# Moving the layer-norm statistics of the last batch of groups 3 to 7 from the Vector engine to the Scalar engine, with an earlier reload of its input slot

A Trainium2 kernel in raw Bass, reviewed for correctness before it was run.

## The reference

~~~python
import numpy as np
import jax
import jax.numpy as jnp
def _softmax(x, axis=-1):
    return jax.nn.softmax(x, axis=axis)
def _gelu(x):
    return jax.nn.gelu(x, approximate=True)
def _silu(x):
    return jax.nn.silu(x)
def _sigmoid(x):
    return jax.nn.sigmoid(x)
def _layernorm(x, axis=-1, eps=1e-05):
    m = jnp.mean(x, axis=axis, keepdims=True)
    v = jnp.var(x, axis=axis, keepdims=True)
    return (x - m) / jnp.sqrt(v + eps)
def _scatter_add(tgt, idx, src, axis=0):
    return tgt.at[idx].add(src)
def _segment_sum(src, seg, n):
    return jax.ops.segment_sum(src, seg, n)
kernel_name = 'mk_adj_preln_d1_adj_r2_b8da49'
def setup_inputs(seed: int=0):
    np.random.seed(seed)
    _w = jnp.asarray
    def _rec_inputs():
        import jax
        import jax.numpy as jnp
        _gk = jax.random.key(seed)
        x = 7.22e-05 + 1 * jax.random.normal(jax.random.fold_in(_gk, 1), (32, 256, 1024), jnp.float32)
        _w = (1.0 + jnp.arange(256, dtype=jnp.float32)) ** (-0.5)
        _w = _w / _w.mean()
        _pij = jnp.clip(0.0078125 * _w[:, None] * _w[None, :], 0.0, 1.0)
        _a = jax.random.uniform(jax.random.fold_in(_gk, 2), (256, 256)) < _pij
        _a = jnp.logical_or(_a, jnp.swapaxes(_a, -1, -2))
        _a = jnp.logical_or(_a, jnp.eye(256, dtype=bool))
        _af = _a.astype(jnp.float32)
        _af = _af * jax.random.uniform(jax.random.fold_in(_gk, 3), (256, 256), jnp.float32, 0.05, 0.0885215)
        adj = _af
        return (x, adj)
    x, adj = _rec_inputs()
    def _L0_gnn_setup():
        import jax, jax.numpy as jnp
        import numpy as np
        B, S, N = (8, 256, 1024)
        HID = 256
        K = 8
        def _construct_adj(x, k):
            Bn, Sn, Nn = x.shape
            fv = x.mean(axis=1)
            nf = fv / jnp.linalg.norm(fv, axis=1, keepdims=True)
            sim = nf[:, :, None] * nf[:, None, :]
            kk = min(k, Nn - 1)
            _, idx = jax.lax.top_k(sim, kk + 1)
            idx = idx[..., 1:]
            b_ix = jnp.arange(Bn)[:, None, None]
            r_ix = jnp.arange(Nn)[None, :, None]
            adj = jnp.zeros((Bn, Nn, Nn), x.dtype).at[b_ix, r_ix, idx].set(1.0)
            adj = jnp.maximum(adj, jnp.swapaxes(adj, 1, 2))
            d = jnp.arange(Nn)
            adj = adj.at[:, d, d].set(1.0)
            return adj
        def _gc(x, adj, W, b):
            deg = adj.sum(axis=2, keepdims=True)
            deg = jnp.where(deg == 0, jnp.ones_like(deg), deg)
            h = x @ W.T + b
            return jnp.einsum('bij,bjh->bih', adj / deg, h)
        key = jax.random.key(seed)
        k0, k1, k2 = jax.random.split(key, 3)
        x = jax.random.normal(k0, (B, S, N), jnp.float32)
        W1 = jax.random.normal(k1, (HID, S), jnp.float32) * 0.02
        b1 = jnp.zeros((HID,), jnp.float32)
        W2 = jax.random.normal(k2, (S, HID), jnp.float32) * 0.02
        b2 = jnp.zeros((S,), jnp.float32)
        return {'x': x, 'W1': W1, 'b1': b1, 'W2': W2, 'b2': b2}
    _L0_gnn_all = _L0_gnn_setup()
    _L0_gnn_in = {k: v for k, v in _L0_gnn_all.items() if k in ('b1', 'b2')}
    del _L0_gnn_all
    return {'x': x, 'adj': adj, 'L0_gnn_b1': _L0_gnn_in['b1'], 'L0_gnn_b2': _L0_gnn_in['b2']}
def reference(x, adj, L0_gnn_b1, L0_gnn_b2):
    import jax
    import jax.numpy as jnp
    def _L0_gnn_ref(x, W1, b1, W2, b2):
        import jax, jax.numpy as jnp
        import numpy as np
        B, S, N = (8, 256, 1024)
        HID = 256
        K = 8
        def _construct_adj(x, k):
            Bn, Sn, Nn = x.shape
            fv = x.mean(axis=1)
            nf = fv / jnp.linalg.norm(fv, axis=1, keepdims=True)
            sim = nf[:, :, None] * nf[:, None, :]
            kk = min(k, Nn - 1)
            _, idx = jax.lax.top_k(sim, kk + 1)
            idx = idx[..., 1:]
            b_ix = jnp.arange(Bn)[:, None, None]
            r_ix = jnp.arange(Nn)[None, :, None]
            adj = jnp.zeros((Bn, Nn, Nn), x.dtype).at[b_ix, r_ix, idx].set(1.0)
            adj = jnp.maximum(adj, jnp.swapaxes(adj, 1, 2))
            d = jnp.arange(Nn)
            adj = adj.at[:, d, d].set(1.0)
            return adj
        def _gc(x, adj, W, b):
            deg = adj.sum(axis=2, keepdims=True)
            deg = jnp.where(deg == 0, jnp.ones_like(deg), deg)
            h = x @ W.T + b
            return jnp.einsum('bij,bjh->bih', adj / deg, h)
        adj = _construct_adj(x, K)
        xr = jnp.swapaxes(x, 1, 2)
        h = jax.nn.relu(_gc(xr, adj, W1, b1))
        h = _gc(h, adj, W2, b2)
        return jnp.swapaxes(h, 1, 2)
    h = jnp.maximum(_layernorm(x, axis=-1), 0.0)
    x = x + _L0_gnn_ref(h, adj, L0_gnn_b1, adj, L0_gnn_b2)
    return x
_drawn_inputs = setup_inputs
def setup_inputs(seed=0):
    import zlib
    import numpy as np
    out = dict(_drawn_inputs(seed))
    spreads = {'L0_gnn_b1': (0.0, 0.555), 'L0_gnn_b2': (0.0, 0.1)}
    factors = {}
    for name, (base, spread) in spreads.items():
        noise = np.random.default_rng([zlib.crc32(name.encode()), seed]).standard_normal(out[name].shape)
        drawn = base * np.exp(spread * noise) if base else spread * noise
        out[name] = jnp.asarray(drawn.astype(out[name].dtype))
    for name, factor in factors.items():
        out[name] = (out[name] * factor).astype(out[name].dtype)
    return out
~~~

## The kernel before

This version passed the check below.

Parts that the change does not touch are left out, as marked.

~~~python
import concourse.bass as bass
from concourse import mybir
from concourse.alu_op_type import AluOpType as ALU
from contextlib import ExitStack
ACT = mybir.ActivationFunctionType
AX = mybir.AxisListType
F32 = mybir.dt.float32
F16 = mybir.dt.float16
BF16 = mybir.dt.bfloat16
U32 = mybir.dt.uint32
B, S, N = 32, 256, 1024
P = 128
KC = S // P
HALF = 512
NH = N // HALF
TOPK = 8
NC = 8
NU = TOPK
U0 = 1
DEG = float(TOPK + 1)
EPS = 1e-5
BIG = 2.0 ** 100
PAD = 8
TK = 9
LANES = 32
PARTS = 3
GB = P // LANES
SIZES = (4,) * 8
NG = len(SIZES)
FIRST = [sum(SIZES[:g]) for g in range(NG)]
GROUP = [g for g in range(NG) for _ in range(SIZES[g])]
LANE = [n - FIRST[GROUP[n]] for n in range(B)]
NX, NHL, NHF = 12, 10, 3
RB = 8
RG = 3
HMAX = 32.0
TINY = 2.0 ** -40
ROOM = 2.0 ** 14
CLASS_WANT = (1, -2, 0, -3)
UMARK = 16.0
def node_class_constants():
# ... lines 42 to 65 left out
    base[:, 32:64] = np.tile(const, GB)
    mine = (b[:, None] == np.arange(GB)).astype(np.float32)
    return np.concatenate([head, pick.reshape(P, -1), base, isu, mine], 1).astype(np.float32)
C_WANT, C_NEG1, C_NEG2, C_PLAIN, C_SHUT, C_PICK = 0, 1, 2, 3, 4, 5
C_BASE = C_PICK + 64
C_ISU = C_BASE + 96
C_MINE = C_ISU + GB
C_ALL = C_MINE + GB
def gnn_kernel(nc, x, adj_t, bias1, bias1_row, bias2_row, consts, out):
    x_v = x.rearrange("b (k p) n -> b p k n", p=P)
    out_v = out.rearrange("b (k p) n -> b p k n", p=P)
    with ExitStack() as ctx:
        def sb(name, shape, dt=F32):
            return ctx.enter_context(nc.sbuf_tensor(name, shape, dt))
        def sem(name):
            return ctx.enter_context(nc.semaphore(name))
        xs = sb("xs", [P, NX, KC, N])
        hl = sb("hl", [P, NHL, 2, KC, N], F16)
        hf = sb("hf", [P, NHF, N])
# ... lines 85 to 91 left out
        ones = sb("ones", [P, P], F32)
        ones_h = sb("ones_h", [P, P], F16)
        eps = sb("eps", [P, 1])
        spare = sb("spare", [P, 8])
        sc = sb("sc", [P, 12])
        bound = sb("bound", [P, 5])
        expo = sb("expo", [P, 3], U32)
        plain9 = sb("plain9", [P, 1])
        fv = sb("fv", [P, N + PAD])
        kind = sb("kind", [P, N], F16)
        onehot = sb("onehot", [P, 2, N], BF16)
        wa = onehot[:, 1].bitcast(F32).rearrange("p (k s) -> p k s", k=KC)
        top = sb("top", [P, 2, 8])
        idx = sb("idx", [P, 8], U32)
        count = sb("count", [P, 1])
        cr = sb("cr", [P, 96], F16)
        bn = sb("bn", [P, 2, KC, 2, 6])
        mv = sb("mv", [P, RB, KC, 2])
        std = sb("std", [P, RB, KC])
        nw = sb("nw", [P, 6, KC])
        r0 = sb("r0", [P, RB, KC])
        rstd = sb("rstd", [P, RB, KC])
        nbias = sb("nbias", [P, RB, KC])
        s_all = sb("s_all", [P, RG, GB, KC])
        gat = sb("gat", [P, GB, NU, 2, KC], F16)
        hu = sb("hu", [P, GB, KC, NU])
        s_t = sb("s_t", [P, GB, KC])
        s_u = sb("s_u", [P, GB, KC])
        nd = sb("nd", [P, 2, 96])
        rdeg = sb("rdeg", [P, 2, GB, NC])
        rdeg9 = sb("rdeg9", [P, 2, GB, NC])
        q1 = sb("q1", [P, KC, 64])
        q1u = sb("q1u", [P, KC, GB, NU])
        q1r = sb("q1r", [P, KC, GB, LANES])
        v1 = sb("v1", [P, 2, KC, 64])
        nv = sb("nv", [P, KC, GB, NC])
        pt = sb("pt", [P, 6, KC, GB])
        p2 = sb("p2", [P, KC, GB, NC])
        acc = sb("acc", [P, 2, NH, KC, GB])
        ka = sb("ka", [P, 2, KC, GB])
        yu = sb("yu", [P, KC, GB, NU])
# ... lines 133 to 144 left out
        ps = [ctx.enter_context(nc.psum_tensor(f"ps{i}", [P, KC, HALF], F32)) for i in range(3)]
        pf = ctx.enter_context(nc.psum_tensor("pf", [P, HALF], F32))
        pm = ctx.enter_context(nc.psum_tensor("pm", [P, HALF], F32))
        pm_n = pm[:, 0:96]
        pm_q = pm[:, 128:256].rearrange("p (m c) -> p m c", m=KC)
        pm_r = pm[:, 256:512]
        ps_w = ps[0][:, 0, 0:S]
        S_, S_I, S_9, S_9I, S_99, S_C2, S_81 = range(7)
        def scal(i):
            return sc[:, i:i + 1]
        x_in = [[sem(f"x_in{s}{k}") for k in range(KC)] for s in range(NX)]
        stored = [sem(f"stored{s}") for s in range(NX)]
        loaded = sem("loaded")
        const_ready = sem("const_ready")
        wabs = sem("wabs")
        wsum = sem("wsum")
        scale_step = sem("scale_step")
        scale_ready = sem("scale_ready")
        w_hi = sem("w_hi")
        w_ready = sem("w_ready")
        rows_ready = sem("rows_ready")
        stats_done = sem("stats_done")
        mv_done = sem("mv_done")
        std_ready = sem("std_ready")
        r0_ready = sem("r0_ready")
        newton = sem("newton")
        coef_ready = sem("coef_ready")
        h_ready = sem("h_ready")
        hi_ready = sem("hi_ready")
        lo_ready = sem("lo_ready")
        fv_ready = sem("fv_ready")
        fv_copied = sem("fv_copied")
        topk = sem("topk")
        idx_ready = sem("idx_ready")
        onehot_ready = sem("onehot_ready")
        count_ready = sem("count_ready")
        cr_ready = sem("cr_ready")
        n_ready = sem("n_ready")
        nd_ready = sem("nd_ready")
        rdeg_ready = sem("rdeg_ready")
        gathered = sem("gathered")
        hu_ready = sem("hu_ready")
# ... lines 187 to 209 left out
        lo2_ready = sem("lo2_ready")
        l2_ps = sem("l2_ps")
        done = sem("done")
        def batches(g):
            return range(FIRST[g], FIRST[g] + SIZES[g])
        def is_group(g):
            return 0 <= g < NG
        def is_batch(n):
            return 0 <= n < B
        def ends(g):
            if g < 0:
                return 0
            return FIRST[g] + SIZES[g] if g < NG else B
        def front(g, q):
            if g + 1 >= NG:
                return None
            n = max(ends(g + 1) - 1, 0) + q
            stop = max(ends(g + 2) - 1, 0) if g + 2 < NG else B
            return n if n < stop else None
        def unit(g, i):
            of = NH * SIZES[g]
            layer, u = (1, i) if i < of else (2, i - of)
            return layer, FIRST[g] + u // NH, u % NH
        def units(g, q):
            return [unit(g, i) for i in range(q * SIZES[g], (q + 1) * SIZES[g])] if is_group(g) else []
        def place(layer, n, half):
            g = GROUP[n]
            return 2 * NH * FIRST[g] + (layer - 1) * NH * SIZES[g] + NH * LANE[n] + half
        def unit_of_place(i):
            g = max(k for k in range(NG) if 2 * NH * FIRST[k] <= i)
            return unit(g, i - 2 * NH * FIRST[g])
        def means_bank(g, half):
            return pm if half == 1 and g < 2 else pf
        def hold(dve, s, value, column):
            dve.wait_ge(s, value)
            dve.memset(spare[:, column:column + 1], 0.0)
        block = ctx.enter_context(nc.Block())
        @block.sync
        def _(sp):
            def load(n):
                for k in range(KC):
                    sp.dma_start(xs[:, n % NX, k], x_v[n, :, k]).then_inc(x_in[n % NX][k], 16)
            for n in range(FIRST[1] + 1):
                load(n)
            for dst, src in ((wt[:], adj_t.rearrange("(k p) o -> p k o", p=P)), (cs[:], consts),
                             (b1[:], bias1), (b1r[:], bias1_row.to_broadcast([P, S])),
                             (b2r[:], bias2_row.to_broadcast([P, S]))):
                sp.dma_start(dst, src).then_inc(loaded, 16)
            for n in range(FIRST[1] + 1, NX):
                load(n)
            for n in range(B):
                sp.wait_ge(done, NH * (n + 1))
                sp.dma_start(out_v[n], xs[:, n % NX]).then_inc(stored[n % NX], 16)
                if n >= 1 and n - 1 + NX < B:
                    sp.wait_ge(stored[(n - 1) % NX], 16 * ((n - 1) // NX + 1))
                    load(n - 1 + NX)
            for n in range(B - NX, B):
                sp.wait_ge(stored[n % NX], 16 * (n // NX + 1))
        @block.tensor
        def _(pe):
            pe.wait_ge(const_ready, 5)
            def weight_sums():
                pe.wait_ge(wabs, 1)
                for k in range(KC):
                    last = pe.matmul(ps_w, ones[:], wa[:, k], start=(k == 0), stop=(k == KC - 1))
                last.then_inc(wsum, 1)
            def first_means(n):
                o = slice(LANE[n] * LANES, (LANE[n] + 1) * LANES)
                for k in range(KC):
                    for part, s in ((0, hi_ready), (1, lo_ready)):
                        pe.wait_ge(s, KC * n + k + 1)
                        for half in range(NH):
                            last = pe.matmul(means_bank(0, half)[o, :], ones_h[:, 0:LANES],
                                             hl[:, n % NHL, part, k, half * HALF:(half + 1) * HALF],
                                             start=(k == 0 and part == 0), stop=(k == KC - 1 and part == 1))
                            if n == FIRST[1] - 1 and k == KC - 1 and part == 1:
                                last.then_inc(fv_ready, 1)
            def main(layer, n, half):
                slot, cols = n % NHL, slice(half * HALF, (half + 1) * HALF)
                i = place(layer, n, half)
                if i >= 3:
                    was, m, h = unit_of_place(i - 3)
                    pe.wait_ge(lo2_ready if was == 1 else done, NH * m + h + 1)
                if layer == 1:
                    pe.wait_ge(lo_ready, KC * (n + 1))
                else:
                    pe.wait_ge(lo2_ready, NH * n + half + 1)
                    if half == 0:
                        pe.wait_ge(yu_put, n + 1)
                if i == 0:
                    pe.wait_ge(w_ready, 1)
                for m in range(KC):
                    o = slice(m * P, (m + 1) * P)
                    for k in range(KC):
                        for w, part in ((wh, 0), (wh, 1), (wl, 0)):
                            pe.matmul(ps[i % 3][:, m], w[:, k, o], hl[:, slot, part, k, cols],
                                      start=(k == 0 and w is wh and part == 0), stop=False)
            def rows(layer, n, half):
                g, cols = GROUP[n], slice(half * HALF, (half + 1) * HALF)
                i = place(layer, n, half)
                if half == 0:
                    pe.wait_ge(l1w_ready if layer == 1 else l2w_ready, GB * g + LANE[n] + 1)
                if half == 0 and n == FIRST[g]:
                    pe.wait_ge(onehot_ready, g + 1)
                w = (l1w if layer == 1 else l2w)[:, LANE[n]]
                for m in range(KC):
                    last = pe.matmul(ps[i % 3][:, m], w[:, m * P:(m + 1) * P], onehot[:, g % 2, cols],
                                     start=False, stop=True)
                last.then_inc(l1_ps if layer == 1 else l2_ps, 1)
            def means(g, half):
                cols = slice(half * HALF, (half + 1) * HALF)
                pe.wait_ge(lo_ready, KC * ends(g))
                bank = means_bank(g, half)
                if g == 1 and half == 1:
                    pe.wait_ge(v1_ready, KC)
                elif NH * g + half > 0:
                    pe.wait_ge(fv_copied, NH * g + half)
                for k in range(KC):
                    for part in range(2):
                        for n in batches(g):
                            o = slice(LANE[n] * LANES, (LANE[n] + 1) * LANES)
                            last = pe.matmul(bank[o, :], ones_h[:, 0:LANES], hl[:, n % NHL, part, k, cols],
                                             start=(k == 0 and part == 0), stop=(k == KC - 1 and part == 1))
                last.then_inc(fv_ready, 1)
            def class_sizes(g):
                pe.wait_ge(cr_ready, 2 * (g + 1))
                pe.wait_ge(row_x, 2 * g + 1)
                pe.matmul(pm_n, ones_h[:], cr[:], start=True, stop=True).then_inc(n_ready, 1)
            def plain_rows(g):
                pe.wait_ge(q1r_ready, g + 1)
                if g > 0:
                    pe.wait_ge(row_x, 2 * g)
                else:
                    pe.wait_ge(fv_copied, NH)
                for k in range(KC):
                    last = pe.matmul(pm_r, q1r[:, k].rearrange("p b c -> p (b c)"), wt[:, k],
                                     start=(k == 0), stop=(k == KC - 1))
                last.then_inc(row_ps, 1)
            def times_q1(g):
                pe.wait_ge(q1_ready, 4 * (g + 1))
                pe.wait_ge(nd_ready, g + 1)
                pe.wait_ge(row_x, 2 * g + 1)
                for m in range(KC):
                    for k in range(KC):
                        last = pe.matmul(pm_q[:, m], wt[:, k, m * P:(m + 1) * P], q1[:, k],
                                         start=(k == 0), stop=(k == KC - 1))
                last.then_inc(wq1_ready, 1)
            def times_q2(g):
                pe.wait_ge(q2_ready, KC * (g + 1))
                pe.wait_ge(v1_ready, KC * (g + 1))
                if g == 0:
                    pe.wait_ge(fv_copied, 2 * NH)
                for k in range(KC):
                    last = pe.matmul(pm_r, q2[:, k].rearrange("p b c -> p (b c)"), wt[:, k],
                                     start=(k == 0), stop=(k == KC - 1))
                last.then_inc(row_ps, 1)
            EARLY = 3
            first_means(0)
# ... lines 368 to 377 left out
            for g in range(NG):
                for i, u in enumerate(units(g, 0)):
                    if g > 0 or i >= EARLY:
                        main(*u)
                    rows(*u)
                    if i == (3 if g == 0 else 1):
                        times_q1(g)
                if g > 0 and is_group(g + 1):
                    means(g + 1, 0)
                for i, u in enumerate(units(g, 1)):
                    main(*u)
                    rows(*u)
                    if g > 0 and i == 1 and is_group(g + 1):
                        means(g + 1, 1)
                if g == 0:
# ... lines 393 to 411 left out
                for u in fourth[1:3]:
                    main(*u)
                    rows(*u)
                if is_group(g + 1):
                    class_sizes(g + 1)
                for u in fourth[3:]:
                    main(*u)
                    rows(*u)
        @block.scalar
        def _(act):
            act.wait_ge(const_ready, 5)
            act.activation(spare[:, 6:7], eps[:], ACT.Sqrt)
            def prepare():
                act.wait_ge(scale_ready, 1)
                act.activation(wh[:], wt[:], ACT.Copy, scale=scal(S_)).then_inc(w_hi, 1)
            def root(n):
                if not is_batch(n):
                    return
                act.wait_ge(mv_done, KC * (n + 1))
                act.activation(std[:, n % RB], mv[:, n % RB, :, 1], ACT.Sqrt, bias=eps[:]
                               ).then_inc(std_ready, 1)
            def h_chunk(n, k):
                c = KC * n + k
                if k == 0:
                    act.wait_ge(coef_ready, n + 1)
                if c >= NHF:
                    act.wait_ge(lo_ready, c - NHF + 1)
                act.activation(hf[:, c % NHF], xs[:, n % NX, k], ACT.Relu, bias=nbias[:, n % RB, k:k + 1],
                               scale=rstd[:, n % RB, k:k + 1],
                               accum_out=s_all[:, GROUP[n] % RG, LANE[n], k:k + 1]).then_inc(h_ready, 1)
            def h_hi(n, k):
                c = KC * n + k
                act.wait_ge(h_ready, c + 1)
                if n >= NHL:
                    act.wait_ge(l2_ps, NH * (n - NHL + 1))
                act.activation(hl[:, n % NHL, 0, k], hf[:, c % NHF], ACT.Copy).then_inc(hi_ready, 1)
            def means_copy(g, half):
                act.wait_ge(fv_ready, NH * g + half + 1)
                if half == 0 and g > 0:
                    act.wait_ge(topk, TK * g)
                act.activation(fv[:, half * HALF:(half + 1) * HALF], means_bank(g, half)[:], ACT.Copy).then_inc(fv_copied, 1)
            def y_hi(n, half):
                i, g = place(1, n, half), GROUP[n]
                act.wait_ge(l1_ps, NH * n + half + 1)
                for m in range(KC):
                    last = act.activation(hl[:, n % NHL, 0, m, half * HALF:(half + 1) * HALF], ps[i % 3][:, m],
                                          ACT.Relu, accum_out=acc[:, g % 2, half, m, LANE[n]:LANE[n] + 1])
                last.then_inc(hi2_ready, 1)
            def class_values(g):
                act.wait_ge(wq1_ready, g + 1)
                if g > 1:
                    act.wait_ge(q2_ready, KC * (g - 1))
                for m in range(KC):
                    act.activation(v1[:, g % 2, m], pm_q[:, m], ACT.Relu, bias=b1[:, m:m + 1]
                                   ).then_inc(v1_ready, 1)
            def split_rows(r):
                act.wait_ge(row_x, r + 1)
                act.activation(ra[:], rx[:], ACT.Copy).then_inc(row_a, 1)
                act.wait_ge(row_t, r + 1)
                act.activation(rb[:], rt[:], ACT.Copy).then_inc(row_b, 1)
            def class_count(g):
                act.wait_ge(onehot_ready, g + 1)
                act.activation(kind[:], onehot[:, g % 2], ACT.Copy, accum_out=count[:]).then_inc(count_ready, 1)
            def make_h(n, k):
                if n is not None:
                    h_chunk(n, k)
                    h_hi(n, k)
# ... lines 479 to 536 left out
            for g in range(1, NG):
# ... lines 538 to 541 left out
                y_hi(*us[1][1:])
                root(FIRST[g] + 8)
                class_values(g)
                for u in us[2:]:
                    y_hi(*u[1:])
                root(FIRST[g] + 9)
                n, us = front(g, 1), units(g, 1)
                if is_group(g + 1):
                    means_copy(g + 1, 0)
                make_h(n, 0)
                y_hi(*us[0][1:])
                make_h(n, 1)
                y_hi(*us[1][1:])
                if is_group(g + 1):
                    means_copy(g + 1, 1)
                for u in us[2:]:
                    y_hi(*u[1:])
                n = front(g, 2)
                make_h(n, 0)
                make_h(n, 1)
                split_rows(2 * g + 1)
                root(FIRST[g] + 10)
                n = front(g, 3)
                make_h(n, 0)
                make_h(n, 1)
                if is_group(g + 1):
                    class_count(g + 1)
                    split_rows(2 * (g + 1))
                root(FIRST[g] + 11)
        @block.gpsimd
        def _(pool):
            pool.memset(eps[:], EPS).then_inc(const_ready, 1)
            pool.memset(ones[:], 1.0).then_inc(const_ready, 1)
            pool.memset(q1r[:], 0.0).then_inc(const_ready, 1)
            pool.memset(q2[:], 0.0).then_inc(const_ready, 1)
            pool.memset(ones_h[:], 1.0).then_inc(const_ready, 1)
            NEWTON = 6
            def coefs(n):
                if not is_batch(n):
                    return
                base, s = NEWTON * n, n % RB
                var, mean, r = mv[:, s, :, 1], mv[:, s, :, 0], r0[:, s]
                pool.wait_ge(r0_ready, n + 1)
                if n > 0:
# ... lines 586 to 597 left out
            def gather(n):
                g, j, slot = GROUP[n], LANE[n], n % NHL
                if n == FIRST[g]:
                    pool.wait_ge(idx_ready, g + 1)
                    if g > 0:
# ... lines 603 to 622 left out
            def class_q1(g):
# ... lines 624 to 626 left out
                if g > 0:
                    pool.wait_ge(wq1_ready, g)
                else:
                    pool.wait_ge(scale_ready, 3)
                kb = "p b k -> p k b"
# ... lines 632 to 649 left out
            STEPS = 12
# ... lines 651 to 678 left out
            USTEPS = 7
            def u_nodes(g):
# ... lines 681 to 696 left out
                if g > 0:
                    pool.wait_ge(yu_put, FIRST[g])
                hi_v = yhl[:, :, 0].rearrange("p b k u -> p k b u")
                pool.tensor_copy(hi_v, ys[:]).then_inc(yhl_ready, 1)
# ... lines 701 to 703 left out
            def put_u(n):
                g = GROUP[n]
                if n == FIRST[g]:
                    pool.wait_ge(yhl_ready, 2 * (g + 1))
                pool.wait_ge(lo2_ready, NH * n + 1)
                pool.tensor_copy(hl[:, n % NHL, :, :, U0:U0 + NU], yhl[:, LANE[n]]).then_inc(yu_put, 1)
            LATE = 5
            def late_sums(g):
                s, base, o = g % 2, LATE * g, p2
                pool.wait_ge(p2_ready, 4 * (g + 1))
                pool.wait_ge(u_step, USTEPS * (g + 1))
                pool.wait_ge(hi2_ready, NH * ends(g))
                if g > 0:
                    pool.wait_ge(row_ps, 2 * g)
# ... lines 718 to 758 left out
            for g in range(1, NG):
                first = FIRST[g]
                coefs(first + 8)
                class_sums(g)
                u_nodes(g)
                put_u(first)
                put_u(first + 1)
                coefs(first + 9)
                put_u(first + 2)
                put_u(first + 3)
                late_sums(g)
                if is_group(g + 1):
                    for b in batches(g + 1):
                        gather(b)
                coefs(first + 10)
                if is_group(g + 1):
                    plain_q1(g + 1)
                coefs(first + 11)
                if is_group(g + 1):
                    class_q1(g + 1)
        @block.vector
        def _(dve):
            def stats(n, k, halves=(0, 1)):
                if n is None or not is_batch(n):
                    return
                dve.wait_ge(x_in[n % NX][k], 16 * (n // NX + 1))
                for half in halves:
                    dve.bn_stats(bn[:, n % 2, k, half], xs[:, n % NX, k, half * HALF:(half + 1) * HALF]
                                 ).then_inc(stats_done, 1)
            def mean_var(n):
                if n is None or not is_batch(n):
                    return
                hold(dve, stats_done, NH * KC * (n + 1), 0)
                for k in range(KC):
                    dve.bn_aggr(mv[:, n % RB, k], bn[:, n % 2, k].rearrange("p a c -> p (a c)")
                                ).then_inc(mv_done, 1)
            def root_inverse(n):
                if n is None or not is_batch(n):
                    return
                dve.wait_ge(std_ready, n + 1)
                dve.reciprocal(r0[:, n % RB], std[:, n % RB]).then_inc(r0_ready, 1)
            def h_lo(n, k):
                if n is None:
                    return
                c = KC * n + k
                dve.wait_ge(hi_ready, c + 1)
                dve.tensor_tensor(hl[:, n % NHL, 1, k], hf[:, c % NHF], hl[:, n % NHL, 0, k], ALU.subtract
                                  ).then_inc(lo_ready, 1)
            def y_lo(n, half):
                cols = slice(half * HALF, (half + 1) * HALF)
                dve.wait_ge(hi2_ready, NH * n + half + 1)
                dve.scalar_tensor_tensor(hl[:, n % NHL, 1, :, cols], ps[place(1, n, half) % 3][:], 0.0,
                                         hl[:, n % NHL, 0, :, cols], ALU.max, ALU.subtract
                                         ).then_inc(lo2_ready, 1)
            def final(n, half):
                cols = slice(half * HALF, (half + 1) * HALF)
                dve.wait_ge(l2_ps, NH * n + half + 1)
                dve.scalar_tensor_tensor(xs[:, n % NX, :, cols], ps[place(2, n, half) % 3][:], scal(S_C2),
                                         xs[:, n % NX, :, cols], ALU.mult, ALU.add).then_inc(done, 1)
            def top_a(g):
                base = TK * g
                dve.wait_ge(fv_copied, NH * (g + 1))
                dve.memset(fv[:, N:N + PAD], -1.0).then_inc(topk, 1)
                hold(dve, topk, base + 1, 1)
                dve.max(top[:, 0], fv[:]).then_inc(topk, 1)
                dve.tensor_scalar(kind[:], fv[:, 0:N], 0.0, None, ALU.is_gt).then_inc(topk, 1)
                dve.wait_ge(topk, base + 3)
                dve.memset(top[:, 0, 1:8], -1.0).then_inc(topk, 1)
            def top_b(g):
                hold(dve, topk, TK * g + 4, 2)
                dve.match_replace(fv[:], top[:, 0], fv[:], -1e-30).then_inc(topk, 1)
            def top_c(g):
                hold(dve, topk, TK * g + 5, 3)
                dve.max(top[:, 1], fv[:]).then_inc(topk, 1)
            def top_d(g):
                hold(dve, topk, TK * g + 6, 4)
                dve.max_index(idx[:], top[:, 1], fv[:]).then_inc(idx_ready, 1)
            def top_e(g):
                hold(dve, idx_ready, g + 1, 5)
                dve.match_replace(fv[:], top[:, 1], fv[:], -3.0).then_inc(topk, 1)
            def kinds(g):
                base = TK * g
                dve.wait_ge(topk, base + 7)
                dve.scalar_tensor_tensor(kind[:], fv[:, 0:N], 0.0, kind[:], ALU.min, ALU.add).then_inc(topk, 1)
                dve.wait_ge(topk, base + 8)
                dve.tensor_scalar(kind[:, U0:U0 + NU], kind[:, U0:U0 + NU], UMARK, None, ALU.add
                                  ).then_inc(topk, 1)
            def classes(g):
                dve.wait_ge(topk, TK * (g + 1))
                if g == 0:
                    dve.tensor_scalar(onehot[:, 0], kind[:], cs[:, C_WANT:C_WANT + 1], None, ALU.is_equal,
                                      ALU.add, accum_out=count[:]).then_inc(onehot_ready, 1)
                else:
                    dve.tensor_scalar(onehot[:, g % 2], kind[:], cs[:, C_WANT:C_WANT + 1], None, ALU.is_equal
                                      ).then_inc(onehot_ready, 1)
            def class_counts(g):
                if g == 0:
                    dve.wait_ge(onehot_ready, 1)
                else:
                    dve.wait_ge(count_ready, g)
                dve.tensor_scalar(cr[:, 0:64], cs[:, C_PICK:C_PICK + 64], count[:], None, ALU.mult
                                  ).then_inc(cr_ready, 1)
                full = [P, GB, NU]
                dve.tensor_tensor(cr[:, 64:96].rearrange("p (b u) -> p b u", b=GB),
                                  onehot[:, g % 2, U0:U0 + NU].unsqueeze(1).to_broadcast(full),
                                  cs[:, C_ISU:C_ISU + GB].unsqueeze(2).to_broadcast(full), ALU.mult
                                  ).then_inc(cr_ready, 1)
            def class_degrees(g):
# ... lines 867 to 872 left out
            def top_sums(g):
                dve.wait_ge(gathered, TOPK * ends(g))
                dve.tensor_reduce(s_t[:], gat[:].rearrange("p b u a k -> p b k (u a)"), AX.X, ALU.add
                                  ).then_inc(sums_ready, 1)
            def u_sums(g):
                dve.wait_ge(hu_ready, ends(g))
                dve.tensor_reduce(s_u[:], hu[:], AX.X, ALU.add).then_inc(sums_ready, 1)
            def rows_x(r):
                if r == 0:
                    dve.wait_ge(scale_ready, 3)
                dve.wait_ge(row_ps, r + 1)
                dve.tensor_tensor(rx[:], pm_r, (b1r if r % 2 == 0 else b2r)[:], ALU.add).then_inc(row_x, 1)
            def rows_t(r):
                dve.wait_ge(row_a, r + 1)
                dve.scalar_tensor_tensor(rt[:], ra[:], cs[:, C_NEG1:C_NEG1 + 1], rx[:], ALU.mult, ALU.add
                                         ).then_inc(row_t, 1)
            def rows_w(r):
                dve.wait_ge(row_b, r + 1)
                out_w, ready = (l1w, l1w_ready) if r % 2 == 0 else (l2w, l2w_ready)
                dve.scalar_tensor_tensor(lw[:, r % 2], rb[:], cs[:, C_NEG2:C_NEG2 + 1], rt[:],
                                         ALU.mult, ALU.add).then_inc(row_w, 1)
# ... lines 894 to 906 left out
            def scale_bounds():
                then(dve.tensor_reduce(bound[:, 0:1], b1r[:], AX.X, ALU.max))
                then(dve.tensor_reduce(bound[:, 1:2], b1r[:], AX.X, ALU.min))
                then(dve.memset(expo[:, 0:1], 0x7F800000))
                dve.wait_ge(wsum, 1)
# ... lines 912 to 945 left out
            stats(0, 1)
            mean_var(0)
            root_inverse(0)
            stats(1, 0)
# ... lines 950 to 1035 left out
            stats(9, 1)
            mean_var(9)
            h_lo(8, 1)
            final(*unit(0, 10)[1:])
# ... lines 1040 to 1050 left out
            stats(10, 1)
            mean_var(10)
            class_counts(1)
            rows_t(2)
# ... lines 1055 to 1062 left out
            stats(11, 1)
            mean_var(11)
            h_lo(10, 0)
            root_inverse(11)
            final(*unit(0, 15)[1:])
            h_lo(10, 1)
            for g in range(1, NG):
                to, first = is_group(g + 1), FIRST[g]
                n, us = front(g, 0), units(g, 0)
                if g > 1:
                    final(*unit(g - 1, 15)[1:])
                stats(first + 8, 0)
                h_lo(n, 0)
                y_lo(*us[0][1:])
                stats(first + 8, 1)
                mean_var(first + 8)
                h_lo(n, 1)
                y_lo(*us[1][1:])
                root_inverse(first + 8)
                stats(first + 9, 0)
                y_lo(*us[2][1:])
                stats(first + 9, 1)
                mean_var(first + 9)
                y_lo(*us[3][1:])
                n, us = front(g, 1), units(g, 1)
                h_lo(n, 0)
                y_lo(*us[0][1:])
                root_inverse(first + 9)
                h_lo(n, 1)
                y_lo(*us[1][1:])
                if to:
                    top_a(g + 1)
                y_lo(*us[2][1:])
                stats(first + 10, 0)
                if to:
                    top_b(g + 1)
# ... lines 1099 to 1103 left out
                rows_x(2 * g + 1)
                stats(first + 10, 1, (0,))
                rows_t(2 * g + 1)
                stats(first + 10, 1, (1,))
                rows_w(2 * g + 1)
                mean_var(first + 10)
                final(*us[0][1:])
                h_lo(n, 0)
                root_inverse(first + 10)
                final(*us[1][1:])
                h_lo(n, 1)
                if to:
                    top_sums(g + 1)
                    u_sums(g + 1)
                final(*us[2][1:])
                if to:
                    top_e(g + 1)
                    kinds(g + 1)
                final(*us[3][1:])
                n, us = front(g, 3), units(g, 3)
                if to:
                    classes(g + 1)
                stats(first + 11, 0)
                final(*us[0][1:])
                if to:
                    rows_x(2 * (g + 1))
                h_lo(n, 0)
                if to:
                    class_counts(g + 1)
                    rows_t(2 * (g + 1))
                stats(first + 11, 1)
                if to:
                    rows_w(2 * (g + 1))
                mean_var(first + 11)
                final(*us[1][1:])
                root_inverse(first + 11)
                h_lo(n, 1)
                if to:
                    class_degrees(g + 1)
                    inverse_degrees(g + 1)
                final(*us[2][1:])
            final(*unit(NG - 1, 15)[1:])
_OUT = (B, S, N)
def kernel(x, adj, L0_gnn_b1, L0_gnn_b2):
    import numpy as np
    import concourse.bacc as bacc
    from concourse.bass_utils import run_bass_kernel_spmd
    nc = bacc.Bacc("TRN2", target_bir_lowering=False, num_devices=1, dynamic_dma_scratch_size=1024)
    arrays = {
        "x_dram": np.ascontiguousarray(x),
        "adj_t_dram": np.ascontiguousarray(np.asarray(adj).T),
        "b1_dram": np.ascontiguousarray(np.asarray(L0_gnn_b1).reshape(KC, P).T),
# ... lines 1156 to 1159 left out
    args = [nc.dram_tensor(name, a.shape, mybir.dt.from_np(a.dtype), kind="ExternalInput").ap()
            for name, a in arrays.items()]
    out = nc.dram_tensor("out_dram", _OUT, F32, kind="ExternalOutput").ap()
    gnn_kernel(nc, *args, out)
    r = run_bass_kernel_spmd(nc, [arrays], core_ids=[0])
    return r.results[0]["out_dram"]
~~~

## The change

The Vector engine carries much of the load in the steady-state loop, so the layer-norm statistics of batches 15, 19, 23, 27 and 31 move to the Scalar engine. That engine takes a `Copy` pass with `accum_out` for the mean and a `Square` pass with the negated mean as bias for the variance, and writes both into the existing `mv` slots. The full-width outputs nobody needs go into the half of `onehot` that the previous group has finished with. The sync queue reloads the last slot of a group as soon as that slot is stored, so the data arrives in time, and the counts on `mv_done` and `stats_done` skip the moved batches.

~~~diff
--- before.py
+++ after.py
@@ -106,8 +106,10 @@
         count = sb("count", [P, 1])
         cr = sb("cr", [P, 96], F16)
         bn = sb("bn", [P, 2, KC, 2, 6])
         mv = sb("mv", [P, RB, KC, 2])
+        sums = sb("sums", [P, 2, KC])
+        minus = sb("minus", [P, KC])
         std = sb("std", [P, RB, KC])
         nw = sb("nw", [P, 6, KC])
         r0 = sb("r0", [P, RB, KC])
         rstd = sb("rstd", [P, RB, KC])
@@ -164,8 +166,11 @@
         w_ready = sem("w_ready")
         rows_ready = sem("rows_ready")
         stats_done = sem("stats_done")
         mv_done = sem("mv_done")
+        act_sums = sem("act_sums")
+        act_means = sem("act_means")
+        act_vars = sem("act_vars")
         std_ready = sem("std_ready")
         r0_ready = sem("r0_ready")
         newton = sem("newton")
         coef_ready = sem("coef_ready")
@@ -239,8 +244,14 @@
             g = max(k for k in range(NG) if 2 * NH * FIRST[k] <= i)
             return unit(g, i - 2 * NH * FIRST[g])
         def means_bank(g, half):
             return pm if half == 1 and g < 2 else pf
+        def on_scalar(n):
+            return n >= NX and n == ends(GROUP[n]) - 1
+        def on_scalar_in(g):
+            return sum(on_scalar(n) for n in range(min(FIRST[g] + NX, B)))
+        def by_vector(n):
+            return sum(not on_scalar(m) for m in range(n + 1))
         def hold(dve, s, value, column):
             dve.wait_ge(s, value)
             dve.memset(spare[:, column:column + 1], 0.0)
         block = ctx.enter_context(nc.Block())
@@ -259,11 +270,13 @@
                 load(n)
             for n in range(B):
                 sp.wait_ge(done, NH * (n + 1))
                 sp.dma_start(out_v[n], xs[:, n % NX]).then_inc(stored[n % NX], 16)
-                if n >= 1 and n - 1 + NX < B:
-                    sp.wait_ge(stored[(n - 1) % NX], 16 * ((n - 1) // NX + 1))
-                    load(n - 1 + NX)
+                last = n == ends(GROUP[n]) - 1
+                for m in ([] if n == FIRST[GROUP[n]] else [n - 1]) + ([n] if last else []):
+                    if m + NX < B:
+                        sp.wait_ge(stored[m % NX], 16 * (m // NX + 1))
+                        load(m + NX)
             for n in range(B - NX, B):
                 sp.wait_ge(stored[n % NX], 16 * (n // NX + 1))
         @block.tensor
         def _(pe):
@@ -426,11 +439,37 @@
                 act.activation(wh[:], wt[:], ACT.Copy, scale=scal(S_)).then_inc(w_hi, 1)
             def root(n):
                 if not is_batch(n):
                     return
-                act.wait_ge(mv_done, KC * (n + 1))
+                if on_scalar(n):
+                    act.wait_ge(act_vars, KC * scalar_count(n))
+                else:
+                    act.wait_ge(mv_done, KC * by_vector(n))
                 act.activation(std[:, n % RB], mv[:, n % RB, :, 1], ACT.Sqrt, bias=eps[:]
                                ).then_inc(std_ready, 1)
+            def scalar_count(n):
+                return n + 1 - by_vector(n)
+            def scalar_stats(g, n):
+                if not is_batch(n):
+                    return
+                done_before, junk = scalar_count(n) - 1, onehot[:, (g + 1) % 2]
+                for k in range(KC):
+                    act.wait_ge(x_in[n % NX][k], 16 * (n // NX + 1))
+                    if g > 0 and k == 0:
+                        act.wait_ge(l2_ps, NH * ends(g - 1))
+                    act.activation(junk, xs[:, n % NX, k], ACT.Copy, accum_out=sums[:, 0, k:k + 1]
+                                   ).then_inc(act_sums, 1)
+                act.wait_ge(act_sums, KC * (2 * done_before + 1))
+                act.activation(mv[:, n % RB, :, 0], sums[:, 0], ACT.Copy, scale=1.0 / N).then_inc(act_means, 1)
+                act.activation(minus[:], sums[:, 0], ACT.Copy, scale=-1.0 / N).then_inc(act_means, 1)
+                act.wait_ge(act_means, 2 * (done_before + 1))
+                for k in range(KC):
+                    act.activation(junk, xs[:, n % NX, k], ACT.Square, bias=minus[:, k:k + 1],
+                                   accum_out=sums[:, 1, k:k + 1]).then_inc(act_sums, 1)
+                act.wait_ge(act_sums, KC * (2 * done_before + 2))
+                for k in range(KC):
+                    act.activation(mv[:, n % RB, k, 1:2], sums[:, 1, k:k + 1], ACT.Copy, scale=1.0 / N
+                                   ).then_inc(act_vars, 1)
             def h_chunk(n, k):
                 c = KC * n + k
                 if k == 0:
                     act.wait_ge(coef_ready, n + 1)
@@ -560,8 +599,9 @@
                 make_h(n, 0)
                 make_h(n, 1)
                 split_rows(2 * g + 1)
                 root(FIRST[g] + 10)
+                scalar_stats(g, FIRST[g] + 11)
                 n = front(g, 3)
                 make_h(n, 0)
                 make_h(n, 1)
                 if is_group(g + 1):
@@ -787,9 +827,9 @@
                                  ).then_inc(stats_done, 1)
             def mean_var(n):
                 if n is None or not is_batch(n):
                     return
-                hold(dve, stats_done, NH * KC * (n + 1), 0)
+                hold(dve, stats_done, NH * KC * by_vector(n), 0)
                 for k in range(KC):
                     dve.bn_aggr(mv[:, n % RB, k], bn[:, n % 2, k].rearrange("p a c -> p (a c)")
                                 ).then_inc(mv_done, 1)
             def root_inverse(n):
@@ -844,8 +884,10 @@
                 dve.tensor_scalar(kind[:, U0:U0 + NU], kind[:, U0:U0 + NU], UMARK, None, ALU.add
                                   ).then_inc(topk, 1)
             def classes(g):
                 dve.wait_ge(topk, TK * (g + 1))
+                if g > 1 and on_scalar_in(g - 1):
+                    dve.wait_ge(act_sums, 2 * KC * on_scalar_in(g - 1))
                 if g == 0:
                     dve.tensor_scalar(onehot[:, 0], kind[:], cs[:, C_WANT:C_WANT + 1], None, ALU.is_equal,
                                       ALU.add, accum_out=count[:]).then_inc(onehot_ready, 1)
                 else:
@@ -1122,20 +1164,17 @@
                 final(*us[3][1:])
                 n, us = front(g, 3), units(g, 3)
                 if to:
                     classes(g + 1)
-                stats(first + 11, 0)
                 final(*us[0][1:])
                 if to:
                     rows_x(2 * (g + 1))
                 h_lo(n, 0)
                 if to:
                     class_counts(g + 1)
                     rows_t(2 * (g + 1))
-                stats(first + 11, 1)
                 if to:
                     rows_w(2 * (g + 1))
-                mean_var(first + 11)
                 final(*us[1][1:])
                 root_inverse(first + 11)
                 h_lo(n, 1)
                 if to:
~~~

## The check

The check is the build for the chip, then a run in the instruction-level simulator with its race detector on. The run must end, and the outputs must be finite and agree with the reference within bounds. The ways it can end:

A. it passes
B. a data race: two accesses to the same memory (SBUF, PSUM or DRAM) that nothing orders, a PSUM bank conflict among them
C. a semaphore race: a wait that different increments can meet, or an increment or clear that is not ordered with a wait and can change what the wait sees
D. deadlock or hang: instructions wait on each other for ever, whether the build finds the cycle, the simulator stops, or the run times out
E. NaN or inf turns up in an output or on the way
F. wrong values: finite, but they differ from the reference by more than the check allows
G. a read of memory that was never written or still holds another tile's data, or an access out of bounds
H. the build refuses the kernel: no space, an operand or instruction that the hardware rules do not allow, or a check of the builder such as low-precision accumulation
I. the chip stops the program with an error

## The review, before the run

**Which batches move.** `on_scalar(n)` holds for 15, 19, 23, 27 and 31. `scalar_stats(g, FIRST[g] + 11)` runs for exactly these at g = 1..5, and `is_batch` stops g = 6 and 7. The removed Vector calls were `stats` and `mean_var` of `first + 11` in the same loop. Batch 11 stays on the Vector engine because of `n >= NX`.

**Counts.**
- `stats_done` and `mv_done` now use `by_vector`. For n = 14 this gives 15, so `root` waits for 30. For n = 16 it gives 16, so it waits for 32, which `mean_var(16)` supplies.
- `act_sums` rises by 4 per moved batch. The waits are `4*done_before + 2` and `4*done_before + 4`.
- `act_means` and `act_vars` rise by 2 per moved batch, and their waits match.
- `std_ready` still rises once per batch in order, so `root_inverse` and `coefs` keep their counts.

**Loads.** Steps n = 1, 2, 3 of a group load 12, 13, then 14 and 15 (plus the group offset), each once and each after its `stored` wait. Batch 31 is loaded at n = 19, and its `x_in[7]` target of 48 is the third load of slot 7.

**Deadlock.**
- `classes(g+1)` waits for `act_sums`, hence for `scalar_stats(g, ...)`.
- Ahead of that on the Scalar engine are `split_rows(2g+1)` and `root(first+10)`. Both are fed by Vector work of the third quarter, before `classes`.
- The load of 4g+11 needs `done` at 8g. The last of those is `final(unit(g-1, 15))`, at or before the start of loop g.
- `root_inverse(first+11)` needs `class_count` and `split_rows(2(g+1))`, which are fed by Vector code placed before it. No cycle appears.

**`onehot` as scratch.** `onehot[:, (g+1) % 2]` holds group g-1. Its last tensor-engine reads are the layer-2 `rows`, closed by `act.wait_ge(l2_ps, NH * ends(g - 1))`. The next writer, `classes(g+1)`, waits for `2 * KC * on_scalar_in(g)`: 4, 8, 12, 16, 20, then 20 again. Each covers all four passes of that loop.

**`mv`, `sums`, `minus`, `bn`.**
- `mv` slot 7 (batch 15) last held batch 7. The Scalar engine has already waited for `coef_ready` beyond that.
- The mean and negated mean are waited for through `act_means` before `Square`. The variance is waited for through `act_vars` before `Sqrt`. The GpSimd read in `coefs` follows through `std_ready` and `r0_ready`.
- Batches 14 and 16 now use the same `bn` half back to back. `root_inverse(14)` lies between them and proves that `bn_aggr(14)` has ended.

**`xs`.** `final(15)` has no Vector wait on `x_in`, but it is ordered through the Scalar wait, `hi_ready`, the matmuls and `l2_ps`.

**Numerics.** The variance is two-pass and centred, with fp32 accumulator outputs. The Trainium skill's ScalarE tables page says the accumulator adds fp32 results, so the bf16 scratch output does not round the sums. Even with rounded terms the mean error would be about 3e-5. The induced shift between node means would be about 1e-6, against a typical top-nine gap near 1e-3.

**Space and rules.** The addition is 24 bytes per partition and three semaphores. SBUF is already nearly full: `xs`, `hl` and `hf` alone take 192,512 bytes. An estimate of the rest, including the unseen tensors, leaves roughly 1 KB. A 16-bit output with fp32 `accum_out` already occurs in `y_hi` and `class_count`.

**Least trusted place.** Within each pass, the k = 0 and k = 1 activations both write all of `junk` with no wait between them. The older code guards even same-engine reuse, as in the `topk` wait before `dve.memset(top[:, 0, 1:8], -1.0)`. A detector that demands a semaphore for same-engine write-after-write would report this pair. The Trainium skill's PSUM page calls the ScalarE queue strict FIFO, and its VectorE page shows only read-after-write going stale on one engine. Nothing reads `junk`, and every real read-after-write here has its wait. This most likely stands.

Chances: A 0.62, B 0.22, C 0.02, D 0.04, E 0.01, F 0.03, G 0.01, H 0.05, I 0.00.

Forecast: A

## The result

The version failed with a data race.

~~~text
RaceCondition: Single-core race (core 0)
WRITE(onehot) without proper synchronization with prior op WRITE(onehot) which is Activation instruction #125, but this WRITE is only synchronized with Activation instructions through #123.
Prior Instruction I-3081 : ACT Activation wait:S[l2_ps]>=8 out=[dt.bfloat16@onehot_set:[[2048, 128], [1, 1024]], dt.float32@sums_set:[[4, 128], [1, 1]]] in=[dt.float32@xs_set+6144:[[24576, 128], [1, 1024]], 0, 1, 0] func=ActivationFunctionType.Copy  update:S[act_sums]++1
Current Instruction I-3083 : ACT Activation wait:S[x_in31]>=32 out=[dt.bfloat16@onehot_set:[[2048, 128], [1, 1024]], dt.float32@sums_set+1:[[4, 128], [1, 1]]] in=[dt.float32@xs_set+7168:[[24576, 128], [1, 1024]], 0, 1, 0] func=ActivationFunctionType.Copy  update:S[act_sums]++1
~~~

## The repair

A later version passed the same check. Against the failing version:

~~~diff
--- before.py
+++ after.py
@@ -452,26 +452,26 @@
                 if not is_batch(n):
                     return
                 done_before, junk = scalar_count(n) - 1, onehot[:, (g + 1) % 2]
                 for k in range(KC):
                     act.wait_ge(x_in[n % NX][k], 16 * (n // NX + 1))
                     if g > 0 and k == 0:
                         act.wait_ge(l2_ps, NH * ends(g - 1))
                     act.activation(junk, xs[:, n % NX, k], ACT.Copy, accum_out=sums[:, 0, k:k + 1]
                                    ).then_inc(act_sums, 1)
-                act.wait_ge(act_sums, KC * (2 * done_before + 1))
+                    act.wait_ge(act_sums, 2 * KC * done_before + k + 1)
                 act.activation(mv[:, n % RB, :, 0], sums[:, 0], ACT.Copy, scale=1.0 / N).then_inc(act_means, 1)
                 act.activation(minus[:], sums[:, 0], ACT.Copy, scale=-1.0 / N).then_inc(act_means, 1)
                 act.wait_ge(act_means, 2 * (done_before + 1))
                 for k in range(KC):
                     act.activation(junk, xs[:, n % NX, k], ACT.Square, bias=minus[:, k:k + 1],
                                    accum_out=sums[:, 1, k:k + 1]).then_inc(act_sums, 1)
-                act.wait_ge(act_sums, KC * (2 * done_before + 2))
+                    act.wait_ge(act_sums, 2 * KC * done_before + KC + k + 1)
                 for k in range(KC):
                     act.activation(mv[:, n % RB, k, 1:2], sums[:, 1, k:k + 1], ACT.Copy, scale=1.0 / N
                                    ).then_inc(act_vars, 1)
             def h_chunk(n, k):
                 c = KC * n + k
                 if k == 0:
                     act.wait_ge(coef_ready, n + 1)
                 if c >= NHF:
                     act.wait_ge(lo_ready, c - NHF + 1)
~~~

## Which parts matter

Each of these was run through the same check:

- only the part of the repair at lines 461 to 461 (from `act.wait_ge(act_sums, KC * (2 * done_before + 1))`) of the failing version: failed with a data race, as before
- only the part of the repair at lines 468 to 468 (from `act.wait_ge(act_sums, KC * (2 * done_before + 2))`) of the failing version: failed with a data race, as before

## Why

**The fault.** The two loops of `scalar_stats` send every full-width output to one scratch region, `junk = onehot[:, (g + 1) % 2]`. In the first loop, k = 0 and k = 1 both write all 1024 columns of it:

`act.activation(junk, xs[:, n % NX, k], ACT.Copy, accum_out=sums[:, 0, k:k + 1]`

Each activation increments `act_sums`, but the wait on that semaphore stood after the loop: `act.wait_ge(act_sums, KC * (2 * done_before + 1))`. Between k = 0 and k = 1 the only wait is on `x_in`. That wait orders the second activation after the input load, not after the first activation.

**Reading the message.**
- The prior write waits for `S[l2_ps]>=8`. `NH * ends(g - 1)` is 2·4 = 8 at g = 1, so this is the first moved batch, 15, with k = 0. Its input offset 6144 is slot 15 % 12 = 3, chunk 0.
- The current write waits for `S[x_in31]>=32`. This is slot 3, chunk 1, with target 16·(15 // 12 + 1) = 32. Its offset 7168 is the second chunk, so k = 1.
- Both outputs are the first half of `onehot`, since (1 + 1) % 2 = 0. The `sums` outputs are one column apart and do not overlap.
- The prior write is Activation instruction #125. The waits in force at the current write prove completion only through #123. The tool does not accept the Scalar engine's program order as an order between these two writes, so it stops there.

The `Square` loop has the same shape: two writes of `junk`, with the wait only afterwards.

**The repair.** Both waits move inside their loops. With d = `done_before`, the first loop now waits for 4d + 1 after k = 0 and 4d + 2 after k = 1. The second waits for 4d + 3 and 4d + 4. The values 4d + 2 and 4d + 4 are the old waits, so what is new is 4d + 1 and 4d + 3. Only the scalar engine increments `act_sums`, and at each new wait it has issued nothing beyond k = 0. The value therefore shows that this very activation has completed.

**Which parts are needed.** Line 461 alone leaves the `Square` pair open, and line 468 alone leaves the `Copy` pair open. Each of these runs failed with a data race, and both together passed. Both lines are needed. The messages of the partial runs are not printed, so the exact pair reported in each of them is inferred from the code.

The race was already closed between the second `Copy` and the first `Square`, by the `act_sums` and `act_means` waits. It was also closed against `classes(g + 1)`, by its own `act_sums` wait. The repair leaves the moved statistics, the load order, the `by_vector` counts and the `classes` wait untouched.

**Cure or silence.** The added waits give a real completion order to two overlapping writes. The bytes they order are scratch that nothing in the printed code reads before `classes` overwrites them, so the computed result does not rest on that order. A separate scratch region per k would also remove the overlap (not run).

The evidence does not show what the extra waits cost in time.

## On a chip

Probably only the checker objects: the printed code never reads what these passes leave in `junk`, the two `accum_out` columns are separate, and `classes` overwrites the region only after all four increments of `act_sums`. This rests on the code and on the strict-FIFO scalar queue already cited in the review; no chip run is shown.

## The review in hindsight

The review named the cause and the pair, but chose A. It wrote that the k = 0 and k = 1 activations "both write all of `junk` with no wait between them", and that a detector that demands a semaphore for same-engine write-after-write "would report this pair".

The step that went wrong was the conclusion drawn from this: "Nothing reads `junk`, and every real read-after-write here has its wait. This most likely stands." That argues harmlessness on a chip, while the check asks whether anything the detector accepts orders the two writes. It assumed without checking that strict FIFO issue counts as such an order.

The printed code pointed the other way. In `top_a`, `dve.wait_ge(topk, base + 3)` stands before `dve.memset(top[:, 0, 1:8], -1.0)`. That is a same-engine write after the write by `dve.max(top[:, 0], fv[:])`, with no read of `top` between them. The review quoted this guard and did not let it decide. The back-to-back activations of `y_hi` and `class_values` in the passing version write different `m` slices, so they were no precedent for an unguarded overlap.

The rest of the review, on counts, loads and the handover of `onehot`, was not contradicted by any run.

## What to carry to other kernels

When an instruction needs an output nobody wants, treat the scratch region like any other buffer: two writes to it in a row on the Scalar or Vector engine need a completion wait or an explicit drain between them, or separate regions. Here the race detector did not take the Scalar engine's program order as an order between two writes, even for data that is never read. When work moves into a loop over chunks, check whether a wait placed after the loop leaves the trips unordered among themselves, and check every loop of that shape, since here repairing one of the two still failed.
